# A change to a kernel

A Trainium2 kernel in Tile. Each change is traced through the code before it is run; then its result is given, and at the end why.

## The inputs

The reference program's inputs, by name, type and shape:

~~~text
x: float32 [32, 128, 32, 32]
L0_conv_weight: float32 [128, 128, 3, 3]
L0_conv_bias: float32 [128]
L1_conv_nin_w: float32 [128, 128]
L1_conv_bn1_g: float32 [128]
L1_conv_bn1_b: float32 [128]
L1_conv_bn1_m: float32 [128]
L1_conv_bn1_v: float32 [128]
L1_conv_in_proj_w: float32 [512, 128]
L1_conv_conv_w: float32 [256, 4]
L1_conv_conv_b: float32 [256]
L1_conv_x_proj_w: float32 [40, 256]
L1_conv_dt_proj_w: float32 [256, 8]
L1_conv_dt_proj_b: float32 [256]
L1_conv_A_log: float32 [256, 16]
L1_conv_D: float32 [256]
L1_conv_out_proj_w: float32 [128, 256]
L1_conv_nin2_w: float32 [128, 128]
L1_conv_bn2_g: float32 [128]
L1_conv_bn2_b: float32 [128]
L1_conv_bn2_m: float32 [128]
L1_conv_bn2_v: float32 [128]
L2_conv_conv1_w: float32 [8, 128]
L2_conv_conv1_b: float32 [8]
L2_conv_bn_g: float32 [8]
L2_conv_bn_b: float32 [8]
L2_conv_bn_m: float32 [8]
L2_conv_bn_v: float32 [8]
L2_conv_convh_w: float32 [128, 8]
L2_conv_convh_b: float32 [128]
L2_conv_convw_w: float32 [128, 8]
L2_conv_convw_b: float32 [128]
L2_conv_mlpx_w1: float32 [128, 128]
L2_conv_mlpx_b1: float32 [128]
L2_conv_mlpx_w2: float32 [128, 128]
L2_conv_mlpx_b2: float32 [128]
L2_conv_mlpy_w1: float32 [128, 128]
L2_conv_mlpy_b1: float32 [128]
L2_conv_mlpy_w2: float32 [128, 128]
L2_conv_mlpy_b2: float32 [128]
L2_conv_adjust_w: float32 [128, 256]
L2_conv_mx_in_w: float32 [512, 128]
L2_conv_mx_conv_w: float32 [256, 1, 4]
L2_conv_mx_conv_b: float32 [256]
L2_conv_mx_xproj_w: float32 [40, 256]
L2_conv_mx_dt_w: float32 [256, 8]
L2_conv_mx_dt_b: float32 [256]
L2_conv_mx_Alog: float32 [256, 16]
L2_conv_mx_D: float32 [256]
L2_conv_mx_out_w: float32 [128, 256]
L2_conv_my_in_w: float32 [512, 128]
L2_conv_my_conv_w: float32 [256, 1, 4]
L2_conv_my_conv_b: float32 [256]
L2_conv_my_xproj_w: float32 [40, 256]
L2_conv_my_dt_w: float32 [256, 8]
L2_conv_my_dt_b: float32 [256]
L2_conv_my_Alog: float32 [256, 16]
L2_conv_my_D: float32 [256]
L2_conv_my_out_w: float32 [128, 256]
L3_conv_pre_w: float32 [4, 128]
L3_conv_pre_b: float32 [4]
L3_conv_q_weights: float32 [2, 4, 3]
L3_conv_post_w: float32 [128, 4]
L3_conv_post_b: float32 [128]
~~~

## The kernel

This version passes the check below. Parts that the changes do not touch are left out, as marked.

~~~python
import math
from contextlib import ExitStack
import ml_dtypes
import numpy as np
import concourse.bacc as bacc
import concourse.bass as bass
import concourse.tile as tile
from concourse import mybir
from concourse.bass_utils import run_bass_kernel_spmd
F32 = mybir.dt.float32
BF16 = mybir.dt.bfloat16
AF = mybir.ActivationFunctionType
# ... lines 13 to 15 left out
P = 128
S = 32
HW = S * S
L = S + 3
DS = 16
DTR = 8
NQ = 4
# ... lines 23 to 34 left out
def constants():
    group = np.kron(np.eye(P // 4), np.full((4, 4), 0.25))
    ident = np.eye(P)
    combos = [(1, a, b, c) for a in (1, -1) for b in (1, -1) for c in (1, -1)]
    turns = np.zeros((NQ, 16))
    offset = np.zeros((16, 1))
# ... lines 41 to 44 left out
        offset[t] = 0.25 * (t // 8)
# ... lines 46 to 55 left out
def halves(a):
# ... lines 57 to 74 left out
def selectors():
# ... lines 76 to 78 left out
    return s.reshape(3 * DS, DS, P).astype(ml_dtypes.bfloat16)
def mamba_arrays(in_w, conv_w, conv_b, xp_w, dt_w, dt_b, a_log, d, out_w, flips):
    ins = [in_w[:, ::-1] if f else in_w for f in flips]
    outs = [out_w[::-1] if f else out_w for f in flips]
    return {
# ... lines 84 to 86 left out
        "pv": halves(np.concatenate([conv_b[:, None], dt_b[:, None], d[:, None], a_log], axis=1)),
        "xw": halves(spread_projection(xp_w).T),
        "dw": spread_rate(dt_w, dt_b),
        "ow": np.stack([halves(w.T) for w in outs], axis=1),
    }
def layout(i):
# ... lines 93 to 95 left out
    out = {
# ... lines 97 to 101 left out
        "vec": np.stack([g(k) for k in VEC], axis=1),
# ... lines 103 to 110 left out
        "adj": halves(g("L2_conv_adjust_w").T),
# ... lines 112 to 121 left out
        ("my", [g("L2_conv_my_" + k) for k in keys2], (False,)),
    ):
        for k, v in mamba_arrays(*args, flips).items():
            out[f"{name}_{k}"] = v
    return {k: np.ascontiguousarray(v) for k, v in out.items()}
def back(ap):
    step, count = ap.ap[-1]
# ... lines 129 to 136 stand in the diff
    def tile(self, shape, dtype, tag, name):
        return self.pool.tile(shape, dtype, tag=tag, name=name, bufs=self.BUFS.get(tag, 1))
class Mamba:
    def __init__(self, k, pool, name, variants):
        nc, d = k.nc, k.d
        self.zw = pool.tile([P, variants, 2 * P], F32, name=f"{name}_zw")
        self.xw = pool.tile([P, 2, P], F32, name=f"{name}_xw")
        self.dw = pool.tile([P, 2 * P], F32, name=f"{name}_dw")
        self.ow = pool.tile([P, variants, 2, P], F32, name=f"{name}_ow")
        self.pv = pool.tile([P, 2, 3 + DS], F32, name=f"{name}_pv")
        self.wc = pool.tile([P, variants, 4, 2 * P], F32, name=f"{name}_wc")
        self.na = pool.tile([P, 2, DS], F32, name=f"{name}_na")
        self.skip = pool.tile([P, 2, P], F32, name=f"{name}_skip")
        for key in ("zw", "xw", "dw", "ow", "pv"):
            nc.scalar.dma_start(getattr(self, key), d[f"{name}_{key}"])
        uw = k.work.tile([P, variants, 2 * P], F32, name=f"{name}_uw", tag="sz")
        nc.sync.dma_start(uw, d[f"{name}_uw"])
        for t in range(4):
            cw = k.work.tile([P, 2 * P], F32, name=f"{name}_cw{t}", tag="cc")
            nc.sync.dma_start(cw, d[f"{name}_cw"][:, t].to_broadcast([P, 2 * P]))
            for v in range(variants):
                nc.vector.tensor_tensor(self.wc[:, v, t], uw[:, v], cw, ALU.mult)
        nc.scalar.activation(self.na, self.pv[:, :, 3:], AF.Exp)
        nc.vector.tensor_scalar(self.na, self.na, -1.0, None, ALU.mult)
        for h in range(2):
            nc.vector.tensor_scalar(self.skip[:, h], k.ident, self.vec(2, h), None, ALU.mult)
    def vec(self, which, h):
        return self.pv[:, h, which : which + 1]
class Stage:
    def __init__(self, run, *, pe=0.0, act=0.0, pool=0.0, dve=0.0, takes=False, gap=1, at=0):
        self.run, self.cost = run, (pe, act, pool, dve)
        self.takes, self.gap, self.at = takes, gap, at
class Direction:
    def __init__(self, k, m, v, taps, here, view, T, *, reverse=False, first=True, last=True, segment=None,
                 turned=False):
        self.turned = turned
# ... lines 173 to 178 stand in the diff
        self.nb = T // self.bl
        self.per = min(4, self.nb)
    def stages(self, at=0):
        k, m, v, T, ch = self.k, self.m, self.v, self.T, self.ch
# ... lines 183 to 194 stand in the diff
                ps = self.ps
                for j in (2 * part, 2 * part + 1):
                    nc.tensor.matmul(
                        self.view(ps), m.wc[:, v, j, h * P : (h + 1) * P], self.taps(j, c),
                        start=(j == 0), stop=(j == 3),
                    )
# ... lines 201 to 207 stand in the diff
        def small(c):
            def run():
# ... lines 210 to 218 stand in the diff
            return run
        def keep():
            self.rows = k.dram.tile([DS, T], F32, tag="rows", name="rows")
            nc.sync.dma_start(self.rows, self.dbl[:DS])
        def turn():
            ps = k.mm()
            for b in range(self.nb):
                nc.tensor.matmul(
                    ps[: self.bl, 32 * b : 32 * (b + 1)],
                    self.dbl[32:64, b * self.bl : (b + 1) * self.bl],
                    k.ident[32:64, 32:64], start=True, stop=True, is_transpose=True,
                )
            self.bt = k.work.tile([P, self.nb, 32], F32, tag="bt", name="bt")
            k.later(
                lambda: nc.scalar.copy(
                    self.bt[: self.bl].rearrange("p b n -> p (b n)"), ps[: self.bl, : 32 * self.nb]
                )
            )
        def split():
            b = self.bt[: self.bl, :, :DS]
            self.three = k.work.tile([P, self.nb, 3, DS], BF16, tag="three", name="three")
            rest = k.work.tile([P, self.nb, DS], F32, tag="rest", name="rest")[: self.bl]
            three = self.three[: self.bl]
            nc.gpsimd.tensor_copy(three[:, :, 0], b)
            nc.gpsimd.tensor_tensor(rest, b, three[:, :, 0], ALU.subtract)
            nc.gpsimd.tensor_copy(three[:, :, 1], rest)
            nc.gpsimd.tensor_tensor(rest, rest, three[:, :, 1], ALU.subtract)
            nc.gpsimd.tensor_copy(three[:, :, 2], rest)
        def unturn():
            ps = k.psm.tile([P, T], BF16, tag="mm", name="mm")
            for b in range(self.nb):
                nc.tensor.matmul(
                    ps[: 3 * DS, b * self.bl : (b + 1) * self.bl],
                    self.three[: self.bl, b].rearrange("p j n -> p (j n)"),
                    k.half[: self.bl, : self.bl], start=True, stop=True, is_transpose=True,
# ... lines 254 to 310 stand in the diff
        ]
# ... lines 312 to 346 stand in the diff
        def chunk(c, cs):
            def run():
                ps = k.mm(self.ch)
                parts = [self.back] if self.carry is None else [self.carry[:, h], self.back]
                todo = [
                    (part, b) for b in range(self.ch // self.bl) for part in parts
                ]
                for at, (part, b) in enumerate(todo):
                    nc.tensor.matmul(
                        ps[:, b * self.bl : (b + 1) * self.bl],
                        part[: self.bl, cs.start // self.bl + b], k.ident[: self.bl, : self.bl],
                        start=(at == 0), stop=(at == len(todo) - 1), is_transpose=True,
                    )
                z = self.sz[:, h, cs]
                k.later(lambda: nc.vector.tensor_tensor(z, ps, z, ALU.mult))
            return run
        return [Stage(chunk(c, cs), pe=0.9, dve=0.7, takes=True) for c, cs in enumerate(self.chunks)]
    def gates(self):
        k, m, T = self.k, self.m, self.T
        nc = k.nc
        def gate(h, c):
            def run():
                if h == 0 and c == 0:
                    self.sz = k.work.tile([P, 2, T], F32, tag="sz", name="sz")
                cs = self.chunks[c]
                ps = k.mm(self.ch)
                nc.tensor.matmul(
                    self.view(ps), m.zw[:, self.v, h * P : (h + 1) * P], self.here(c),
                    start=True, stop=True,
                )
                k.later(
                    lambda: k.silu(self.sz[:, h, cs], ps),
                    more=c + 1 < len(self.chunks),
                )
            return run
        return [
            Stage(gate(h, c), pe=0.9, act=0.6 + 2.6 * c, takes=True)
            for h in range(2) for c in range(len(self.chunks))
        ]
class Plan:
    SLOT = 3.3
    def __init__(self, k):
        self.k, self.streams = k, []
        self.credit = [0.0] * 4
    def add(self, stages, start, end):
        if stages:
            self.streams.append({"left": list(stages), "last": start - 1, "start": start, "end": end})
    def slot(self, i, steps):
        k = self.k
        self.credit = [min(c + self.SLOT - own, self.SLOT) for c, own in zip(self.credit, steps)]
        def slack(s):
            return (s["end"] - i) / sum(stage.gap for stage in s["left"])
        for s in sorted((s for s in self.streams if s["start"] <= i), key=slack):
            stage = s["left"][0]
            if i < max(stage.at, s["last"] + stage.gap):
                continue
            if stage.takes and k.open > 1:
                continue
            if slack(s) > 1.2 and any(c > 0 and c_ <= 0 for c, c_ in zip(stage.cost, self.credit)):
                continue
            stage.run()
            self.credit = [c_ - c for c, c_ in zip(stage.cost, self.credit)]
            s["last"] = i
            s["left"].pop(0)
        late = [s for s in self.streams if s["left"] and s["end"] < i]
        assert not late, (i, [(s["start"], s["end"], len(s["left"])) for s in late])
        self.streams = [s for s in self.streams if s["left"]]
    def alone(self):
        k, i = self.k, 10**6
        while self.streams:
            for s in list(self.streams):
                if not k.sticky:
                    k.flush()
                s["left"].pop(0).run()
                if not s["left"]:
                    self.streams.remove(s)
            if not k.sticky:
                k.flush()
        k.flush()
class Steps:
    SLOTS = 2 * DS
    TURNED = (5, 8, 10, 13, 16, 18, 21, 24, 26, 29, 31)
# ... lines 429 to 434 stand in the diff
        self.steps = steps
        for i in range(3):
            self.load(i)
        for i in range(3):
# ... lines 439 to 471 stand in the diff
        return 0 <= i < len(self.steps)
    def load(self, i):
        if not self.has(i):
            return
        k, (w, h, n) = self.k, self.steps[i]
        self.cc[i] = t = k.work.tile([P, w.T], F32, tag="cc", name="cc")
        k.nc.sync.dma_start(t, w.rows[n : n + 1].to_broadcast([P, w.T]))
    def decay(self, i):
        if not self.has(i):
            return
# ... lines 482 to 488 stand in the diff
        if not self.has(i):
            return
        k, (w, h, n) = self.k, self.steps[i]
        self.bu[i] = t = k.psb.tile([P, w.T], F32, tag="bu", name="bu")
        if self.turned(i):
            but = self.but.pop(i)
            for b in range(w.T // P):
                k.nc.tensor.matmul(
                    t[:, b * P : (b + 1) * P], but[:, b], k.ident,
                    start=True, stop=True, is_transpose=True,
                )
            return
        for cs in w.chunks:
            k.nc.tensor.matmul(t[:, cs], k.sel[:, n], w.parts[:, cs], start=True, stop=True)
    def scale(self, i):
        if not self.has(i) or not self.turned(i):
            return
# ... lines 506 to 519 stand in the diff
        k.nc.vector.tensor_tensor_scan(
# ... lines 521 to 526 stand in the diff
    def add(self, i):
        if not self.has(i):
            return
        k, (w, h, n) = self.k, self.steps[i]
        nc, m = k.nc, w.m
        t = self.hh.pop(i)
        blocks = [(b // w.per, b % w.per, slice(b * w.bl, (b + 1) * w.bl)) for b in range(w.nb)]
        if n == 0:
            self.y = [
                k.psy.tile([P, w.per, P], F32, tag=f"y{g}", name=f"y{g}") for g in range(w.nb // w.per)
# ... lines 537 to 551 stand in the diff
            into = self.carry[:, h]
        else:
# ... lines 554 to 560 stand in the diff
        self.n = out.shape[0]
        self.waiting, self.open, self.sticky = [], 0, False
        self.plain = False
    def mm(self, cols=512):
        if len(self.waiting) + self.open > 1:
            self.flush()
        return self.psm.tile([P, cols], F32, tag="mm", name="mm")
    def silu(self, *args, **kw):
        self.nc.scalar.activation(*args, AF.Silu, **kw)
        self.plain = False
    def exps(self):
        if not self.plain:
            self.nc.scalar.preload_act_table_set("natural_log_exp_and_others")
        self.plain = True
    def later(self, read, more=False):
        self.waiting.append(read)
        self.sticky = more
    def flush(self):
        found, self.waiting, self.sticky = self.waiting, [], False
        for read in found:
            read()
    def group_stats(self, xt, pool, mv=None):
# ... lines 583 to 588 left out
        if mv is None:
            mv = pool.tile([P, 2], F32, tag="gn_mv", name="gn_mv")
        ps = self.mm()
# ... lines 592 to 594 left out
        nc.vector.tensor_tensor(dv, ag[:, 0:1], mv[:, 0:1], ALU.subtract)
        nc.vector.scalar_tensor_tensor(dv, dv, dv, ag[:, 1:2], ALU.mult, ALU.add)
        ps = self.mm()
        nc.tensor.matmul(ps[:, 0:1], self.group, dv, start=True, stop=True)
        nc.scalar.activation(dv, ps[:, 0:1], AF.Sqrt, bias=self.eps)
        nc.vector.reciprocal(mv[:, 1:2], dv)
        return mv
    def normalize(self, out, xt, mv):
        self.nc.vector.tensor_scalar(out, xt, mv[:, 0:1], mv[:, 1:2], ALU.subtract, ALU.mult)
    def fold_bn(self, pool, name, g, b, m, v, rows, extra=None):
# ... lines 605 to 607 left out
        nc.scalar.activation(sc, v, AF.Sqrt, bias=self.eps[:rows])
        nc.vector.reciprocal(sc, sc)
        nc.vector.tensor_tensor(sc, sc, g, ALU.mult)
        if extra is None:
            nc.vector.tensor_tensor(sh, m, sc, ALU.mult)
            nc.vector.tensor_tensor(sh, b, sh, ALU.subtract)
        else:
            nc.vector.tensor_tensor(sh, extra, m, ALU.subtract)
            nc.vector.scalar_tensor_tensor(sh, sh, sc, b, ALU.mult, ALU.add)
        return sc, sh
    def stats_stages(self, xt, pool, mv):
        nc = self.nc
        t = {}
        def sums():
# ... lines 622 to 628 left out
            nc.tensor.matmul(t["ps"][:, 0:1], self.group, t["ag"][:, 0:1], start=True, stop=True)
            self.later(spread)
        def spread():
            nc.vector.tensor_copy(mv()[:, 0:1], t["ps"][:, 0:1])
# ... lines 633 to 638 left out
            nc.tensor.matmul(t["ps"][:, 0:1], self.group, t["dv"], start=True, stop=True)
# ... lines 640 to 647 left out
    def run(self):
        tc, nc, d = self.tc, self.nc, self.d
        with ExitStack() as ctx:
            cst = ctx.enter_context(tc.tile_pool(name="cst", bufs=1))
# ... lines 652 to 665 left out
            self.one = cst.tile([P, 1], F32, name="one")
            nc.vector.memset(self.one, 1.0)
            self.less = cst.tile([P, 1], F32, name="less")
# ... lines 669 to 673 left out
            with ExitStack() as scans:
                self.work = Work(scans.enter_context(tc.tile_pool(name="work", bufs=1)))
                self.psm = scans.enter_context(tc.tile_pool(name="psm", bufs=2, space=PSUM))
# ... lines 677 to 685 left out
    def vec(self, name):
        i = VI[name]
        return self.vecs[:, i : i + 1]
    def images(self):
        tc, nc, d = self.tc, self.nc, self.d
        with ExitStack() as ctx:
# ... lines 692 to 710 left out
            def layer0(im):
# ... lines 712 to 727 left out
                def conv(c, row):
                    def run():
                        if row == 0:
                            im.ps = self.mm()
                            self.open += 1
                        for jj in range(3):
                            nc.tensor.matmul(
                                im.ps.rearrange("p (h w) -> p h w", w=S), w0[:, 3 * row + jj],
                                xpad[:, 16 * c + row : 16 * c + row + 16, jj : jj + S],
                                start=(row == 0 and jj == 0), stop=(row == 2 and jj == 2),
                            )
                        if row == 2:
                            self.open -= 1
                            self.later(added(c, im.ps))
# ... lines 742 to 750 left out
                def inner(c):
                    def run():
                        ps = self.mm()
                        nc.tensor.matmul(
                            ps, nin[:, 0], im.g2[:, c * 512 : (c + 1) * 512], start=True, stop=True
                        )
                        self.later(
                            lambda: nc.scalar.activation(
                                hpad[:, 3 + c * 512 : 3 + (c + 1) * 512], ps, AF.Relu,
                                bias=bn[0][1], scale=bn[0][0],
                            )
                        )
# ... lines 763 to 770 left out
            def way_out(im, w):
                def run(c):
                    def run():
                        cs = slice(c * 512, (c + 1) * 512)
                        if w.v == 0 and c == 0:
                            im.o = img.tile([P, HW], F32, tag="tmp", name="o")
                        ps = self.mm()
                        for h in range(2):
                            nc.tensor.matmul(
                                ps, m.ow[:, w.v, h], w.sz[:, h, cs], start=(h == 0), stop=(h == 1)
                            )
                        into = im.o[:, cs]
                        had = into if w.v else im.hpad[:, 3 + c * 512 : 3 + (c + 1) * 512]
                        self.later(
                            lambda: nc.vector.scalar_tensor_tensor(
                                into, ps, 0.25, had, ALU.mult, ALU.add
                            )
                        )
                    return run
                return [Stage(run(c), pe=1.75, dve=0.7, takes=True, gap=2 - c) for c in range(2)]
            def end(im):
                def inner(c):
                    def run():
                        cs = slice(c * 512, (c + 1) * 512)
                        ps = self.mm()
                        nc.tensor.matmul(ps, nin[:, 1], im.o[:, cs], start=True, stop=True)
                        self.later(
                            lambda: nc.scalar.activation(
                                im.o[:, cs], ps, AF.Relu, bias=bn[1][1], scale=bn[1][0]
                            )
                        )
                    return run
                def total():
                    nc.gpsimd.tensor_tensor(im.xt, im.xt, im.o, ALU.add)
                    nc.sync.dma_start(
                        self.x2[im.idx : im.idx + 1].rearrange("a p l -> p (a l)"), im.xt
                    )
                    im.st = img.tile([P, 2 * L + 2], F32, tag="means", name="st")
                    nc.gpsimd.memset(im.st, 0.0)
# ... lines 810 to 818 left out
                def means():
                    st, mv = im.st, im.st[:, 2 * L :]
                    both = st[:, : 2 * L].rearrange("p (a l) -> p a l", a=2)[:, :, 3:]
                    nc.vector.tensor_scalar(both, both, 1.0 / S, mv[:, 0:1], ALU.mult, ALU.subtract)
                    nc.vector.tensor_scalar(both, both, mv[:, 1:2], None, ALU.mult)
                    nc.sync.dma_start(self.stats[:, im.idx], st)
                stats = self.stats_stages(lambda: im.xt, img, lambda: im.st[:, 2 * L :])
                return [
                    *(Stage(inner(c), pe=0.9, act=0.8, takes=True, gap=2 - c) for c in range(2)),
                    Stage(total, pool=2.4, gap=2), Stage(rows, dve=1.3, gap=2),
                    Stage(columns, dve=1.3), *stats, Stage(means, dve=0.5, gap=2),
                ]
            images, ways, plan = [], [], Plan(self)
            for j in range(self.n):
                im = Image()
                im.idx, im.hpad = j, hpads[j % 2]
                images.append(im)
                for v in range(2):
                    for r in range(2):
                        def taps(t, c, hp=im.hpad, r=r):
                            at = (6 - t if r else t) + c * 512
                            return hp[:, at : at + 512]
                        def here(c, hp=im.hpad):
                            return hp[:, 3 + c * 512 : 3 + (c + 1) * 512]
                        ways.append(
                            Direction(
                                self, m, v, taps, here, lambda ps: ps, HW,
                                reverse=bool(r), first=r == 0, last=r == 1, turned=True,
# ... lines 847 to 875 stand in the diff
    def attention(self, right):
        tc, nc, d = self.tc, self.nc, self.d
        T = self.n * S
        ch = min(512, T)
        per = ch // S
        with ExitStack() as ctx:
# ... lines 882 to 889 left out
            mlp = self.work.tile([P, 4, P], F32, tag="but", name="mlp")
# ... lines 891 to 896 left out
            chunks = [(c, slice(c * ch, (c + 1) * ch)) for c in range(T // ch)]
            biases = [self.vec("L2_conv_convh_b"), self.vec("L2_conv_convw_b")]
            g8s, ways = [], []
            both8 = self.work.tile([8, 2, T], F32, tag="carry", name="g8")
            for a, m in enumerate(ms):
                def taps(t, c, a=a):
                    return self.means[:, c * per : (c + 1) * per, a * L + t : a * L + t + S]
                g8 = both8[:, a]
                g8s.append(g8)
                for c, cs in chunks:
                    ps = self.mm(ch)
                    nc.tensor.matmul(view(ps[:8]), c1, taps(3, c), start=True, stop=True)
                    nc.scalar.activation(g8[:, cs], ps[:8], AF.Gelu, bias=sh, scale=sc)
                ways.append(
# ... lines 911 to 914 left out
            def maps(a):
                def part(c, cs):
                    def run():
                        ps = self.mm(ch)
                        nc.tensor.matmul(ps, chw[:, a], g8s[a][:, cs], start=True, stop=True)
                        nc.scalar.activation(
                            self.maps[:, c * per : (c + 1) * per, a * S : (a + 1) * S],
                            view(ps), AF.Sigmoid, bias=biases[a],
                        )
                    return run
                return [Stage(part(c, cs), pe=0.9, act=0.7, takes=True) for c, cs in chunks]
            def out(a):
                axis = "xy"[a]
                t = {}
                def gate(c, cs):
                    if c == 0:
                        t[1] = self.work.tile([P, T], F32, tag="dbl", name="t1")
                    ps = self.mm(ch)
                    for h in range(2):
                        nc.tensor.matmul(
                            ps, ms[a].ow[:, 0, h], ways[a].sz[:, h, cs], start=(h == 0), stop=False
                        )
                    nc.tensor.matmul(ps, chw[:, a], g8s[a][:, cs], start=False, stop=True)
                    self.later(
                        lambda: nc.scalar.activation(t[1][:, cs], ps, AF.Sigmoid, bias=biases[a])
# ... lines 940 to 946 stand in the diff
                        lambda: nc.scalar.activation(
                            t[2][:, cs], ps, AF.Gelu, bias=self.vec(f"L2_conv_mlp{axis}_b1")
                        )
                    )
                def outer(c, cs):
                    ps = self.mm(ch)
                    nc.tensor.matmul(ps, mlp[:, 2 * a + 1], t[2][:, cs], start=True, stop=True)
                    self.later(
                        lambda: nc.scalar.activation(
                            self.maps[:, c * per : (c + 1) * per, (2 + a) * S : (3 + a) * S],
                            view(ps), AF.Identity, bias=self.vec(f"L2_conv_mlp{axis}_b2"),
                        )
                    )
                return [
                    Stage(lambda part=part, c=c, cs=cs: part(c, cs), pe=1.8, act=0.7, takes=True, gap=2 - c)
                    for part in (gate, inner, outer) for c, cs in chunks
                ]
            with tc.manual_schedule():
                each = Steps.SLOTS
# ... lines 966 to 981 stand in the diff
    def sine(self, pool, name, turns, rows, cols):
        nc = self.nc
        k = pool.tile([rows, cols], F32, name=name)
        nc.vector.tensor_scalar(k, turns, MAGIC, None, ALU.add)
        nc.vector.tensor_scalar(k, k, MAGIC, None, ALU.subtract)
        nc.vector.tensor_tensor(turns, turns, k, ALU.subtract)
        nc.scalar.activation(turns, turns, AF.Sin, scale=TWO_PI)
    def circuit(self, keep, pool):
# ... lines 990 to 992 left out
        signs, offset, start, ez = small[:NQ, 0:16], small[:, 16:17], small[:, 17:33], small[:NQ, 33:65]
# ... lines 994 to 1002 left out
        ps = self.mm()
# ... lines 1004 to 1006 left out
        ps = self.mm()
# ... lines 1008 to 1010 left out
        ps = self.mm()
# ... lines 1012 to 1017 left out
        nc.vector.tensor_tensor(ang[:, 1], phi, omega, ALU.subtract)
        nc.vector.tensor_copy(ang[:, 2], theta)
        nc.vector.tensor_scalar(ang[:, :3], ang[:, :3], 1.0 / (4.0 * math.pi), None, ALU.mult)
# ... lines 1021 to 1024 left out
        for at, (x, y, neg) in enumerate(
            ((ca, ct, 1), (sa, ct, 1), (sa, ct, -1), (cb, st, 1), (cb, st, -1), (sb, st, 1))
        ):
            nc.vector.scalar_tensor_tensor(u[:, at], x, float(neg), y, ALU.mult, ALU.mult)
        nsb = pool.tile([16, g], F32, name="nsb")
        nc.vector.tensor_scalar(nsb, u[:, 5], -1.0, None, ALU.mult)
# ... lines 1031 to 1038 left out
        for layer in range(2):
            for w in range(NQ):
                gate = layer * NQ + w
                new = pool.tile([16, 2, 16], F32, name=f"state_{layer}_{w}")
                split = lambda t, part, bit: t[:, part].rearrange(
# ... lines 1044 to 1061 left out
            for w in range(NQ):
                target = (w + layer % (NQ - 1) + 1) % NQ
                new = pool.tile([16, 2, 16], F32, name=f"cnot_{layer}_{w}")
# ... lines 1065 to 1149 left out
~~~

## The check

Each version is built for the chip and then run in the instruction-level simulator with its race detector on. The run must end, and the outputs must be finite and agree with the reference within bounds. A version can fail by a data race, a semaphore race, a deadlock, NaN or inf, wrong values, a read of memory that it has not written, or a refusal by the build. The simulator fills memory that was never written with NaN and refuses most reads of bytes that still belong to an earlier tile. Tile gives a tile its slot at its first write; tiles of one tag take their slots in the order in which the code first writes them, while other ready work may be reordered; a deadlock over slots is found when the kernel is built. The race detector takes semaphore waits and drains, with what follows from them, as order. Queue order serves between TensorE's matmuls and transposes, except in the row-tile case below; on another engine it does not order a compute instruction's write after an earlier compute instruction's read, whatever the distance. It also counts as data races, when nothing orders them, two engines on one PSUM bank and 32-partition quadrant, reads included; two matmuls from different row tiles of one tiling mode into one bank and quadrant; and two Pool instructions in which different Q7 cores both read or both write the same 16 partitions, the cores being counted from each operand's start partition. A wait on an engine's compute instruction covers its earlier compute instructions. Most reads of SBUF or PSUM bytes last written under another tensor's name are refused, padding included.

## Change 1, to the kernel above

~~~diff
--- before.py
+++ after.py
@@ -129,8 +129,8 @@
     return bass.AP(ap.tensor, ap.offset + step * (count - 1), [*ap.ap[:-1], (-step, count)])
 class Work:
     BUFS = {
-        "uc": 2, "dt": 2, "du": 2, "parts": 2, "dbl": 2, "cc": 3, "da": 5, "hh": 3,
-        "bt": 2, "but": 2,
+        "uc": 4, "dt": 3, "du": 3, "dut": 2, "parts": 2, "dbl": 2, "cc": 3, "da": 5, "hh": 4,
+        "bt": 2, "but": 3,
     }
     def __init__(self, pool):
         self.pool = pool
@@ -173,6 +173,7 @@
         self.k, self.m, self.v, self.T = k, m, v, T
         self.taps, self.here, self.view = taps, here, view
         self.reverse, self.first, self.last, self.segment = reverse, first, last, segment
+        self.uc, self.dt, self.du, self.dut = [None] * 2, [None] * 2, [None] * 2, [None] * 2
         self.ch = min(512, T)
         self.chunks = [slice(c, c + self.ch) for c in range(0, T, self.ch)]
         self.bl = min(P, T)
@@ -183,12 +184,12 @@
         nc = k.nc
         n = len(self.chunks)
         blocks = [(h, c) for h in range(2) for c in range(n)]
-        def new(tag, dtype=F32, halves=True):
-            return k.work.tile([P, 2, T] if halves else [P, T], dtype, tag=tag, name=tag)
+        def new(tag):
+            return k.work.tile([P, T], F32, tag=tag, name=tag)
         def project(h, c, part):
             def run():
-                if (h, c, part) == (0, 0, 0):
-                    self.uc = new("uc")
+                if (c, part) == (0, 0):
+                    self.uc[h] = new("uc")
                 if part == 0:
                     self.ps = k.mm(ch)
                     k.open += 1
@@ -201,7 +202,7 @@
                 if part == 1:
                     k.open -= 1
                     k.later(
-                        lambda: k.silu(self.uc[:, h, self.chunks[c]], ps, bias=m.vec(0, h)),
+                        lambda: k.silu(self.uc[h][:, self.chunks[c]], ps, bias=m.vec(0, h)),
                         more=c + 1 < n,
                     )
             return run
@@ -210,9 +211,9 @@
                 cs = self.chunks[c]
                 ps = k.mm(ch)
                 if c == 0:
-                    self.dbl = new("dbl", halves=False)
+                    self.dbl = new("dbl")
                 for h in range(2):
-                    nc.tensor.matmul(ps, m.xw[:, h], self.uc[:, h, cs], start=(h == 0), stop=(h == 1))
+                    nc.tensor.matmul(ps, m.xw[:, h], self.uc[h][:, cs], start=(h == 0), stop=(h == 1))
                 k.later(
                     lambda: nc.scalar.activation(self.dbl[:, cs], ps, AF.Identity, bias=k.ones)
                 )
@@ -254,57 +255,6 @@
                 )
             self.parts = k.work.tile([3 * DS, T], BF16, tag="parts", name="parts")
             k.later(lambda: nc.scalar.copy(self.parts, ps[: 3 * DS]))
-        def rate(h):
-            def run():
-                if h == 0:
-                    self.dt, self.du, self.w = new("dt"), new("du"), new("sp_w")
-                for c, cs in enumerate(self.chunks):
-                    ps = x(h, c)
-                    e = self.du[:, h, cs]
-                    k.later(lambda e=e, ps=ps: nc.scalar.activation(e, ps, AF.Abs))
-            return run
-        def x(h, c):
-            at = 32 * (2 * h + c)
-            ps = k.mm(ch)
-            nc.tensor.matmul(
-                ps, m.dw[at : at + 32, h * P : (h + 1) * P], self.dbl[at : at + 32, self.chunks[c]],
-                start=True, stop=True,
-            )
-            return ps
-        def whole(h):
-            def run():
-                for c, cs in enumerate(self.chunks):
-                    ps = x(h, c)
-                    dt = self.dt[:, h, cs]
-                    k.later(
-                        lambda dt=dt, ps=ps: nc.vector.scalar_tensor_tensor(
-                            dt, ps, 0.0, dt, ALU.max, ALU.add
-                        )
-                    )
-            return run
-        def expo():
-            k.exps()
-            nc.scalar.activation(self.du, self.du, AF.Exp, scale=-1.0)
-        def log():
-            k.exps()
-            nc.scalar.activation(self.dt, self.du, AF.Ln, bias=k.one)
-        def rounded(h):
-            def run():
-                w = self.w[:, h]
-                nc.scalar.activation(w, self.du[:, h], AF.Identity, bias=k.one)
-                nc.scalar.activation(w, w, AF.Identity, bias=k.less)
-            return run
-        def total(what, h):
-            out, a, b, op = {
-                "lost": ("w", "w", "du", ALU.subtract), "log": ("dt", "dt", "w", ALU.subtract),
-                "du": ("du", "dt", "uc", ALU.mult),
-            }[what]
-            def run():
-                o, a_, b_ = (getattr(self, t)[:, h] for t in (out, a, b))
-                nc.gpsimd.tensor_tensor(o, a_, b_, op)
-            return run
-        def totals(what):
-            return [Stage(total(what, h), pool=2.3) for h in range(2)]
         taken = [
             Stage(project(h, c, part), pe=1.75, act=0.7 + 2.6 * part * c, takes=part == 0, at=at - 14)
             for h, c in blocks for part in range(2)
@@ -312,35 +262,72 @@
         small_ = [Stage(small(c), pe=1.75, act=0.6, takes=True, gap=1 if c else 3) for c in range(n)]
         return [
             *taken, *small_, Stage(keep, gap=2),
-            Stage(turn, pe=0.9, act=0.4, takes=True),
-            Stage(rate(0), pe=1.2, act=1.2, takes=True, at=at + 1),
-            Stage(split, pool=1.8), Stage(rate(1), pe=1.2, act=1.2, takes=True),
-            Stage(unturn, pe=0.9, act=1.0, takes=True, gap=2), Stage(expo, act=1.9),
-            *(Stage(rounded(h), act=2.3) for h in range(2)), Stage(log, act=2.0),
-            *totals("lost"), *totals("log"),
-            *(Stage(whole(h), pe=1.2, dve=1.4, takes=True, gap=2 - h) for h in range(2)),
-            *totals("du"),
+            Stage(turn, pe=0.9, act=0.4, takes=True), Stage(split, pool=1.8, gap=2),
+            Stage(unturn, pe=0.9, act=1.0, takes=True, gap=2), *self.rates(0, at + 2),
         ]
-    def turns(self):
+    def rates(self, h, at=0):
+        k, m, T = self.k, self.m, self.T
+        nc = k.nc
+        t = {}
+        def new(tag):
+            return k.work.tile([P, T], F32, tag=tag, name=tag)
+        def rate():
+            self.dt[h], self.du[h] = new("dt"), new("du")
+            t["relu"], t["w"] = new("relu"), new("w")
+            for c, cs in enumerate(self.chunks):
+                at = 32 * (2 * h + c)
+                ps = k.mm(self.ch)
+                nc.tensor.matmul(
+                    ps, m.dw[at : at + 32, h * P : (h + 1) * P], self.dbl[at : at + 32, cs],
+                    start=True, stop=True,
+                )
+                k.later(parted(cs, ps))
+        def parted(cs, ps):
+            def run():
+                nc.scalar.activation(self.du[h][:, cs], ps, AF.Abs)
+                nc.scalar.activation(t["relu"][:, cs], ps, AF.Relu)
+            return run
+        def expo():
+            k.exps()
+            nc.scalar.activation(self.du[h], self.du[h], AF.Exp, scale=-1.0)
+        def rounded():
+            nc.scalar.activation(t["w"], self.du[h], AF.Identity, bias=k.one)
+            nc.scalar.activation(t["w"], t["w"], AF.Identity, bias=k.less)
+        def log():
+            k.exps()
+            nc.scalar.activation(self.dt[h], self.du[h], AF.Ln, bias=k.one)
+        def lost():
+            nc.gpsimd.tensor_tensor(t["w"], t["w"], self.du[h], ALU.subtract)
+        def whole(name, op):
+            def run():
+                nc.gpsimd.tensor_tensor(self.dt[h], self.dt[h], t[name], op)
+            return run
+        def weighed():
+            nc.gpsimd.tensor_tensor(self.du[h], self.dt[h], self.uc[h], ALU.mult)
+        return [
+            Stage(rate, pe=1.2, act=2.4, takes=True, at=at), Stage(expo, act=1.2, gap=2),
+            Stage(rounded, act=2.3), Stage(log, act=1.2), Stage(lost, pool=2.4),
+            Stage(whole("relu", ALU.add), pool=2.4), Stage(whole("w", ALU.subtract), pool=2.4),
+            Stage(weighed, pool=2.4),
+        ]
+    def turns(self, h):
         k = self.k
         nc, B = k.nc, self.T // P
-        def turn(h, g):
+        def turn(g):
             def run():
-                if (h, g) == (0, 0):
-                    self.dut = k.work.tile([P, 2, B, P], F32, tag="dut", name="dut")
+                if g == 0:
+                    self.dut[h] = k.work.tile([P, B, P], F32, tag="dut", name="dut")
                 ps = k.mm()
                 for b in range(4):
                     at = (4 * g + b) * P
                     nc.tensor.matmul(
-                        ps[:, b * P : (b + 1) * P], self.du[:, h, at : at + P], k.ident,
+                        ps[:, b * P : (b + 1) * P], self.du[h][:, at : at + P], k.ident,
                         start=True, stop=True, is_transpose=True,
                     )
-                into = self.dut[:, h, 4 * g : 4 * g + 4].rearrange("p b d -> p (b d)")
+                into = self.dut[h][:, 4 * g : 4 * g + 4].rearrange("p b d -> p (b d)")
                 k.later(lambda: nc.scalar.copy(into, ps))
             return run
-        return [
-            Stage(turn(h, g), pe=0.5, act=0.6, takes=True) for h in range(2) for g in range(B // 4)
-        ]
+        return [Stage(turn(g), pe=0.5, act=0.6, takes=True) for g in range(B // 4)]
     def finish(self, h):
         k = self.k
         nc = k.nc
@@ -429,6 +416,7 @@
     def __init__(self, k):
         self.k = k
         self.cc, self.da, self.hh, self.bu, self.but = {}, {}, {}, {}, {}
+        self.sums = None
     def run(self, ways, plan):
         k = self.k
         steps = [(w, h, n) for w in ways for h in range(2) for n in range(DS)]
@@ -439,33 +427,34 @@
             self.decay(i)
         self.spread(0)
         self.input(0)
-        for i in range(len(steps)):
+        for i in range(len(steps) + 2):
             self.decay(i + 3)
+            self.evict()
             if not k.sticky:
                 k.flush()
             self.spread(i + 1)
             self.scan(i)
             self.input(i + 1)
-            plan.slot(i, self.load_of(i))
-            self.scale(i + 3)
+            if self.has(i):
+                plan.slot(i, self.load_of(i))
+            self.scale(i + 4)
             self.weigh(i)
-            self.add(i - 1)
+            self.add(i - 2)
             self.load(i + 3)
-        self.add(len(steps) - 1)
+        self.evict()
         k.flush()
     def turned(self, i):
         return self.steps[i][0].turned and i % self.SLOTS in self.TURNED
     def load_of(self, i):
-        n = (i - 1) % DS
+        n = (i - 2) % DS
         pe, act, pool, dve = 1.0, 1.15, 2.4, 2.3
         if n == 0:
-            pe += 3.4
-        if n == DS - 1:
+            pe += 2.2
             act += 1.2
         if self.has(i + 1):
             pe += 1.0 if self.turned(i + 1) else 0.5
             dve += 0.0 if self.turned(i + 1) else 1.25
-        if self.has(i + 3) and self.turned(i + 3):
+        if self.has(i + 4) and self.turned(i + 4):
             act += 2.5
         return pe, act, pool, dve
     def has(self, i):
@@ -482,7 +471,7 @@
         k, (w, h, n) = self.k, self.steps[i]
         self.da[i] = t = k.work.tile([P, w.T], F32, tag="da", name="da")
         k.exps()
-        k.nc.scalar.activation(t, w.dt[:, h], AF.Exp, scale=w.m.na[:, h, n : n + 1])
+        k.nc.scalar.activation(t, w.dt[h], AF.Exp, scale=w.m.na[:, h, n : n + 1])
         if w.segment:
             k.nc.gpsimd.memset(t[:, 0 :: w.segment], 0.0)
     def spread(self, i):
@@ -506,14 +495,16 @@
         k, (w, h, n) = self.k, self.steps[i]
         self.but[i] = t = k.work.tile([P, w.T // P, P], F32, tag="but", name="but")
         for b in range(w.T // P):
-            k.nc.scalar.activation(t[:, b], w.dut[:, h, b], AF.Copy, scale=w.bt[:, b, n : n + 1])
+            k.nc.scalar.activation(t[:, b], w.dut[h][:, b], AF.Copy, scale=w.bt[:, b, n : n + 1])
     def input(self, i):
         if not self.has(i) or self.turned(i):
             return
         k, (w, h, n) = self.k, self.steps[i]
         t = self.bu[i]
-        k.nc.vector.tensor_tensor(t, w.du[:, h], t, ALU.mult)
+        k.nc.vector.tensor_tensor(t, w.du[h], t, ALU.mult)
     def scan(self, i):
+        if not self.has(i):
+            return
         k, (w, h, n) = self.k, self.steps[i]
         way = back if w.reverse else (lambda ap: ap)
         self.hh[i] = t = k.work.tile([P, w.T], F32, tag="hh", name="hh")
@@ -521,6 +512,8 @@
             way(t), way(self.da.pop(i)), way(self.bu.pop(i)), 0.0, ALU.mult, ALU.add
         )
     def weigh(self, i):
+        if not self.has(i):
+            return
         k, (w, h, n) = self.k, self.steps[i]
         t = self.hh[i]
         k.nc.gpsimd.tensor_tensor(t, t, self.cc.pop(i), ALU.mult)
@@ -537,15 +530,19 @@
             ]
             for g, b, at in blocks:
                 nc.tensor.matmul(
-                    self.y[g][: w.bl, b], w.uc[:, h, at], m.skip[:, h], start=(b == 0), stop=False
+                    self.y[g][: w.bl, b], w.uc[h][:, at], m.skip[:, h], start=(b == 0), stop=False
                 )
         for g, b, at in blocks:
             nc.tensor.matmul(
                 self.y[g][: w.bl, b], t[:, at], k.ident,
                 start=False, stop=(n == DS - 1 and b == w.per - 1), is_transpose=True,
             )
-        if n < DS - 1:
+        if n == DS - 1:
+            self.sums = (w, h)
+    def evict(self):
+        if self.sums is None:
             return
+        k, (w, h), self.sums = self.k, self.sums, None
         if not w.last:
             if h == 0:
                 self.carry = k.work.tile([P, 2, w.nb, P], F32, tag="carry", name="carry")
@@ -554,7 +551,7 @@
             w.back = into = k.work.tile([P, w.nb, P], F32, tag="back", name="back")
             w.carry = None if w.first else self.carry
         for g, y in enumerate(self.y):
-            nc.scalar.copy(into[: w.bl, g * w.per : (g + 1) * w.per], y[: w.bl])
+            k.nc.scalar.copy(into[: w.bl, g * w.per : (g + 1) * w.per], y[: w.bl])
 class Kernel:
     def __init__(self, tc, d, out):
         self.tc, self.nc, self.d, self.out = tc, tc.nc, d, out
@@ -847,29 +844,30 @@
                             )
                         )
             with tc.manual_schedule():
+                w = ways[0]
                 plan.add(
-                    layer0(images[0]) + ways[0].stages() + ways[0].turns() + ways[1].stages()[:12], 0, 0
+                    layer0(images[0]) + w.stages() + w.turns(0) + w.rates(1) + w.turns(1)
+                    + ways[1].stages()[:10], 0, 0,
                 )
                 plan.alone()
                 each = Steps.SLOTS
                 for k, w in enumerate(ways):
                     j, q = divmod(k, 4)
                     at = k * each
-                    if k:
-                        plan.add(w.turns(), at - 3, at + 1)
                     if w.last:
                         plan.add(w.gates(), at - 11, at + 14)
-                        plan.add(w.finish(0), at + 17, at + 30)
+                        plan.add(w.finish(0), at + 19, at + 31)
                     if q == 2:
-                        plan.add(ways[k - 1].finish(1) + way_out(images[j], ways[k - 1]), at + 1, at + 14)
+                        plan.add(ways[k - 1].finish(1) + way_out(images[j], ways[k - 1]), at + 3, at + 16)
                     if q == 0 and j:
-                        plan.add(ways[k - 1].finish(1) + way_out(images[j - 1], ways[k - 1]), at + 1, at + 14)
-                        plan.add(end(images[j - 1]), at + 15, at + 42)
+                        plan.add(ways[k - 1].finish(1) + way_out(images[j - 1], ways[k - 1]), at + 3, at + 16)
+                        plan.add(end(images[j - 1]), at + 17, at + 44)
                     if q == 1 and j + 1 < self.n:
                         plan.add(layer0(images[j + 1]), at + 11, at + 49)
                     if k + 1 < len(ways):
-                        done = 0 if k else 12
-                        plan.add(ways[k + 1].stages(at)[done:], at - 14, at + each - 5)
+                        done, b = 0 if k else 10, ways[k + 1]
+                        plan.add(b.stages(at)[done:] + b.turns(0), at - 14, at + each)
+                        plan.add(b.rates(1, at + 19) + b.turns(1), at + 19, at + each + 11)
                 Steps(self).run(ways, plan)
                 plan.add(ways[-1].finish(1) + way_out(images[-1], ways[-1]) + end(images[-1]), 0, 0)
                 plan.alone()
@@ -940,7 +938,7 @@
                     )
                 def inner(c, cs):
                     if c == 0:
-                        t[2] = self.work.tile([P, T], F32, tag="sp_w", name="t2")
+                        t[2] = self.work.tile([P, T], F32, tag="relu", name="t2")
                     ps = self.mm(ch)
                     nc.tensor.matmul(ps, mlp[:, 2 * a], t[1][:, cs], start=True, stop=True)
                     self.later(
@@ -966,16 +964,17 @@
                 plan = Plan(self)
                 ahead = ways[1].stages()
                 done = 5 * T // ch
-                plan.add(ways[0].stages() + ahead[:done], 0, 0)
+                plan.add(ways[0].stages() + ways[0].rates(1) + ahead[:done], 0, 0)
                 plan.alone()
                 for a, w in enumerate(ways):
                     plan.add(w.gates(), a * (each + 8) + 1, a * each + 14)
                     plan.add(maps(a), a * each + 4, a * each + 28)
-                    plan.add(w.finish(0), a * each + 17, a * each + 30)
+                    plan.add(w.finish(0), a * each + 19, a * each + 31)
                 plan.add(ahead[done:], 1, each - 4)
+                plan.add(ways[1].rates(1), 19, each + 11)
                 way_out = out(0)
-                plan.add(ways[0].finish(1) + way_out[: len(chunks)], each + 1, each + 8)
-                plan.add(way_out[len(chunks) :], each + 9, 2 * each - 2)
+                plan.add(ways[0].finish(1) + way_out[: len(chunks)], each + 3, each + 9)
+                plan.add(way_out[len(chunks) :], each + 10, 2 * each - 2)
                 Steps(self).run(ways, plan)
                 plan.add(ways[1].finish(1) + out(1), 0, 0)
                 plan.alone()
~~~

### Trace

1. Hunks in order.
- `BUFS`: uc 4, dt 3, du 3, dut 2, hh 4, but 3.
- `Direction.__init__`: per-half lists.
- `new`, `project`, `small`: uc becomes one [P, T] tile per half.
- Old `rate`..`totals` are removed, and tag sp_w goes with them.
- New `rates(h)`: tags dt, du, relu, w; two ScalarE reads of `ps`; GpSimd sums.
- `turns(h)`: dut per half.
- `Steps.run`: two more trips, `evict()` at the start of a trip, `scale(i + 4)`, `add(i - 2)`.
- `scan` and `weigh` gain guards; the copy of y moves to `evict`.
- The image plan and attention plan get new windows; `t2` moves to tag relu.

2. SBUF space at T = 1024, where a [P, T] fp32 tile is 4 KiB per partition.
- Before: uc 16, dt 16, du 16, sp_w 8, dut 8, hh 12, but 8, total 84 KiB.
- After: uc 16, dt 12, du 12, dut 8, relu 4, w 4, hh 16, but 12, total 84 KiB.
- There is no growth, and the PSUM tags are unchanged.

3. Arithmetic.
- The old result was dt = ln(1+e) − (w − e) + max(x, 0). The new one is ln(1+e) + relu(x) − (w − e), then du = dt·uc. The terms are the same in another order.
- Operands: `parted` reads PSUM twice on ScalarE, so one engine only. All GpSimd operands (dt, du, relu, w, uc) are SBUF tiles that start at partition 0.
- Inside `rate`, `at = 32 * (2 * h + c)` is local and gives 0, 32, 64, 96 as before. The `Stage(..., at=at)` still sees the outer argument.

4. Is `parted` traced before `expo`?
- In `Steps.run`, `rate` at trip i queues readers with `more=False`, and `k.flush()` at trip i+1 runs them unless a stage run after `rate` in that slot has set `k.sticky`. `expo` has gap 2.
- In `alone`, the flush precedes each stage unless `k.sticky` is set, and `rate` leaves it unset.
- The second `k.mm` in `rate` flushes if waiting plus open exceeds 1, as the old `rate` did.
- The two row-tile matmuls go to separate `ps` tiles, which share no bank while both are live, and a write to a reused slot waits for the earlier tile's readers. This likely closes.

5. y accumulation and `evict`.
- For step j with n = 15, `add(j)` runs at trip j+2 and sets `self.sums`.
- `evict` at the top of trip j+3 copies `self.y`. `add(j+1)` with n = 0 replaces `self.y` later in that same trip, so the copy reads the old tiles.
- Last step N−1: `add` runs at trip N+1, and the `evict()` after the loop copies it.
- `finish(0)` needs step at+15, evicted at trip at+18; its window starts at at+19.
- `finish(1)` of the previous way needs step at−1, evicted at the top of trip at+2; its window starts at at+3.
- `finish(0)` ends by at+31, before `back` is replaced at at+34. `finish(1)` ends before at+16, and the next `back` belongs to a later last way.

6. hh and but slots.
- hh[i] is written at trip i and last read at trip i+2, so three are live against 4 slots.
- but[i+4] is written at trip i and read by `spread` at trip i+3. TURNED steps are at least 2 apart (8, 10; 29, 31), so at most two are live against 3 slots.
- `scale` starts at step 4 and the first turned step is 5, so none is skipped.

7. Is `w.dut[h]` ready for `scale(i + 4)`?
- For way b starting at A = at+32, the first turned step is A+5 with h = 0, scaled at trip A+1. `b.turns(0)` ends by at+32 = A, and its copy is flushed at the top of A+1.
- The first turned step with h = 1 is A+16, scaled at trip A+12. `b.turns(1)` ends by at+43 = A+11 and is flushed at the top of A+12.
- dut has 2 slots. dut[0] of b takes the slot of dut[0] of w, last read at trip at+9. dut[1] of w is last read at trip at+27 (step at+31), before dut[1] of b needs that slot.

8. Is `w.dt[0]` ready for `decay`?
- `decay(A)` is traced at the top of trip A−3 = at+29, so `whole("w")` of `b.rates(0)` must run by trip at+28. `input(A)` at trip A−1 needs `weighed` by trip A−2, because `input` precedes `plan.slot`.
- The window `at - 14, at + each` no longer forces this. The old end was at+27; the new end is at+32 with only `weighed` and two turns behind `whole("w")`.
- The stream has 8 + 2 + 1 + 3 + 8 + 2 = 24 stages with gap total 30, and `rate` is held to at+2 or later.
- A stage is deferred for credit only while `slack(s) > 1.2`. For `whole("w")` the remaining gaps sum to 4, so (at+32−i)/4 ≤ 1.2 first holds at i = at+28. That is just in time at the latest.
- The earlier stages are forced as follows: `whole("relu")` with sum 5 at at+26, `lost` with sum 6 at at+25, and `weighed` with sum 3 at at+29. All meet their readers, and none of them has `takes`.
- In practice they run earlier, since pool credit gains 0.9 per trip.

9. The same question for h = 1.
- `decay(A+16)` is at the top of trip A+13 and `input(A+17)` at trip A+16. The window ends at A+11, so both are met.

10. Slot reuse of dt and du (3 slots). The order of writes is w0, w1, b0, b1, c0.
- b1 needs the slot of w0. `rates(1)` starts at at+19; dt[0] of w is last read at trip at+12 and du[0] at trip at+14 (step at+15). Both are free.
- c0 needs the slot of w1. It starts at A+2 or later; w1 is last read before A.
- In the prologue, `stages()[:10]` covers project and small only, so w0 and w1 take two slots.

11. relu and w have one slot each, and two streams use them. Can `b.rates(1)`, from at+19, overlap `b.rates(0)`, or can it overlap `c.rates(0)`, from A+2?
- If rates(1) writes relu on ScalarE at trip at+20 while `whole("relu")` of rates(0) is traced later, the slot waits on a GpSimd reader that follows in program order. That reader depends on ScalarE `log` if `log` is also later, which would be a cycle under `manual_schedule`.
- Estimate for rates(0): the project stages start at at−14, and the first 14 stages (gap total 19) finish near at+5 when unhindered.
- Act credit gains about 2.15 per trip, less 2.5 on about a third of trips, so the four ScalarE stages finish near at+13. The four pool stages at 2.4 each, with a gain of 0.9 per trip, take about 2.7 trips apiece, so `whole("w")` lands near at+19 to at+21.
- relu of rates(1) is written at at+20 or later, and w at at+22 or later. The margin is thin, but the estimate has the readers first, and any reader still pending is on GpSimd, whose inputs are already traced.
- rates(1) is forced as follows: `whole("w")` by A+7, and earlier on credit, from about at+24 onward, near at+32. c's `rate` follows `unturn`, near A+5. Its relu write comes after `whole("relu")`, which is forced by A+5. Its w write at A+7 or later follows `whole("w")`.

12. uc with 4 slots. c's uc[0] at A−14 = at+18 takes the slot of w's uc[0], last read by `add(at)` at trip at+2. c's uc[1] at at+22 or later takes the slot of w's uc[1], last read by `add(at+16)` at trip at+18. Both are free in time.

13. Attention.
- `ways[1].rates(1)` starts at 19 and is the fourth dt and du tile, after dt[0] and du[0] of way 0 are done at trip 14.
- `ahead[done:]` is forced by 28, and its pool stages interleave on the same credits as in step 11.
- `t2` takes tag relu from trip 42. `whole("relu")` has sum 3 against end 43, so it is forced by trip 40, ahead of that write.
- `gate` reuses tag dbl after rates(1) has read dbl near trip 19.

14. Weighing. No certain fault was found. The riskiest new accesses are the single-slot relu and w tiles shared by overlapping `rates` streams, and the `late` assertion on the tighter windows; exact credits were only estimated. The `at + 19` start and the `slack(s) > 1.2` rule close the cases traced. The forecast is a pass, with a slot deadlock as the next most likely outcome.

Verdict before the run: it passes the check (chance of passing: 66 in 100).

### Result

The version deadlocked.

~~~text
DeadlockException: Deadlock detected!
Tile cc_123558 (needed by I-123559, InstDMACopy from kernel.py::467) is waiting for a slot of tag 'cc' (without tag= or offset=, a tile's tag is its name) of pool 'work' (bufs=3); all of that tag's slots are held by cc_123437, cc_123469, cc_123514.
Tile mm_123492 (needed by I-123493, InstMatmult from kernel.py::280) is waiting for a slot of tag 'mm' (without tag= or offset=, a tile's tag is its name) of pool 'psm' (bufs=2); all of that tag's slots are held by mm_123480, mm_123488.
Tile relu_123486 (needed by I-123491, InstActivation from kernel.py::288) is waiting for a slot of tag 'relu' (without tag= or offset=, a tile's tag is its name) of pool 'work' (bufs=1); all of that tag's slots are held by relu_123330.
If the tiles on a line above must be live at the same time, raise bufs= for their tag or give some of them another tag.
  line 1145, in kernel: nc = build(arrays)
  line 1140, in build: with tile.TileContext(nc) as tc:
~~~

## Trying a fix

Step 11 names this cycle: relu_123486, needed by I-123491, waits for the single slot of tag relu, held by relu_123330. Its estimate failed: the window lets a later `rate` precede the earlier readers. The mm and cc lines likely follow. `rate` must wait until `whole("w")` is traced.

~~~diff
--- before.py
+++ after.py
@@ -164,4 +164,5 @@
         return self.pv[:, h, which : which + 1]
 class Stage:
+    lone = False
     def __init__(self, run, *, pe=0.0, act=0.0, pool=0.0, dve=0.0, takes=False, gap=1, at=0):
         self.run, self.cost = run, (pe, act, pool, dve)
@@ -273,4 +274,5 @@
             return k.work.tile([P, T], F32, tag=tag, name=tag)
         def rate():
+            k.rating = True
             self.dt[h], self.du[h] = new("dt"), new("du")
             t["relu"], t["w"] = new("relu"), new("w")
@@ -302,9 +304,12 @@
             def run():
                 nc.gpsimd.tensor_tensor(self.dt[h], self.dt[h], t[name], op)
+                k.rating = name != "w"
             return run
         def weighed():
             nc.gpsimd.tensor_tensor(self.du[h], self.dt[h], self.uc[h], ALU.mult)
+        opening = Stage(rate, pe=1.2, act=2.4, takes=True, at=at)
+        opening.lone = True
         return [
-            Stage(rate, pe=1.2, act=2.4, takes=True, at=at), Stage(expo, act=1.2, gap=2),
+            opening, Stage(expo, act=1.2, gap=2),
             Stage(rounded, act=2.3), Stage(log, act=1.2), Stage(lost, pool=2.4),
             Stage(whole("relu", ALU.add), pool=2.4), Stage(whole("w", ALU.subtract), pool=2.4),
@@ -388,5 +393,5 @@
             if i < max(stage.at, s["last"] + stage.gap):
                 continue
-            if stage.takes and k.open > 1:
+            if (stage.takes and k.open > 1) or (stage.lone and k.rating):
                 continue
             if slack(s) > 1.2 and any(c > 0 and c_ <= 0 for c, c_ in zip(stage.cost, self.credit)):
@@ -558,4 +563,5 @@
         self.n = out.shape[0]
         self.waiting, self.open, self.sticky = [], 0, False
+        self.rating = False
         self.plain = False
     def mm(self, cols=512):
~~~

A new `rate` is held back until the last reader of the earlier relu and w tiles is in program order, so neither single slot can close a cycle, and no space is added. `whole("w")` is forced by at+28 for h = 0 and A+7 for h = 1, so the held stages still have trips left. The remaining risk is a `late` assertion, or a fault in the new windows that the deadlock hid. Chance of passing: 77 in 100.

The patched version passed the check.

The run confirms that `opening.lone` with `k.rating` removes the deadlock. For the check this cures the fault; the patched version was not run on a chip. What it gives up is overlap: the whole of a later `rate`, its matmuls and `Abs` included, waits for `whole("w")`. The forecast's at+28 and A+7 are the image plan's dates. `alone` does not test the flag, and `t2` in tag `relu` still rests on its window.

## Why change 1 failed

The deciding rule is the one in the message: tiles live together need more `bufs` or another tag. Tag `relu` is absent from `BUFS`, so `self.BUFS.get(tag, 1)` gives it one slot. Before the change each direction did this work in one stream, whose window ended before the next direction's `rate`, so `sp_w` was never wanted twice. No `relu` tile existed.

On a chip. The build stops while the instructions are being ordered, so no program exists and nothing reaches a chip.

The trace in hindsight. Step 11 named the hazard and then closed it on a guess: "the estimate has the readers first". It assumed credit timing, although the printed code bounds only the forced dates. For rates(0), `whole("relu")` is forced only at at+26, while rates(1) may write relu at at+20. Step 11's "at at+20 or later" is itself one trip late: when one tile is open, the second `k.mm` in `rate` flushes, as step 4 says, so the write can be traced at at+19. Step 14's claim that the `at + 19` start and the slack rule "close the cases traced" falls with step 11. In the patched version the order no longer rests on these dates.

"any reader still pending is on GpSimd, whose inputs are already traced" was false comfort. By the same rule `log` of rates(0) (sum 7) is forced only at at+24, so an input may be untraced too. Even with its inputs traced, a reader that is traced later can queue behind a `weigh` whose scan needs work queued behind the stalled ScalarE write.

Step 8's forced dates and its count of 24 stages stand; its own date for `whole("relu")`, at+26, is six trips after at+20. Step 13 leans on the same estimate for attention: `whole("relu")` of `ahead` (sum 3, end 28) is forced only at trip 25, while `ways[1].rates(1)` may start at trip 19.

To carry over. When a change splits one stage stream into several with overlapping windows, check each tag that they share against its slots. Where the slots do not cover the tiles that can overlap, either the dates must put the later stream's earliest write after the latest date that the planner allows for the earlier stream's last read, or the code must hold that write back until the read is traced, as the patch does. More slots or separate tags are the other way out. An estimate of typical timing does not close this.
